# A change to a kernel

A Trainium2 kernel in raw Bass. Each change is traced through the code before it is run; then its result is given, and at the end why.

## The inputs

From the reference program:

~~~python
kernel_name = 'mk_metaformer_d2_conv_nchw128_r2_895375'
~~~

The reference program's inputs, by name, type and shape:

~~~text
x: float32 [8, 64, 112, 112]
L0_conv_wq: float32 [32, 64]
L0_conv_wk: float32 [32, 64]
L0_conv_wv: float32 [32, 64]
L0_conv_wo: float32 [64, 32]
L0_conv_bn_gamma: float32 [64]
L0_conv_bn_beta: float32 [64]
L0_conv_bn_mean: float32 [64]
L0_conv_bn_var: float32 [64]
L0_ffn_router_w: float32 [64, 8]
L0_ffn_router_b: float32 [8]
L0_ffn_expert_w: float32 [8, 64, 64]
L0_ffn_expert_b: float32 [8, 64]
L1_conv_pos: float32 [1, 64, 8, 8]
L1_conv_W_in: float32 [64, 256]
L1_conv_conv_w: float32 [128, 4]
L1_conv_conv_b: float32 [128]
L1_conv_W_xproj: float32 [128, 36]
L1_conv_W_dt: float32 [4, 128]
L1_conv_b_dt: float32 [128]
L1_conv_A_log: float32 [128, 16]
L1_conv_Dp: float32 [128]
L1_conv_W_out: float32 [128, 64]
L1_ffn_gate_w: float32 [32, 64]
L1_ffn_gate_b: float32 [32]
L1_ffn_weight1: float32 [32, 65, 256]
L1_ffn_weight2: float32 [32, 257, 64]
~~~

## The kernel

This version passes the check below. Parts that the changes do not touch are left out, as marked.

~~~python
from contextlib import ExitStack
import concourse.bass as bass
from concourse import mybir
F32 = mybir.dt.float32
BF16 = mybir.dt.bfloat16
U32 = mybir.dt.uint32
ALU = mybir.AluOpType
ACT = mybir.ActivationFunctionType
AX = mybir.AxisListType
P = 128
C = 64
WIN = 7
WT = WIN * WIN
WP = 64
NE = 8
WS = 8
ST = WS * WS
CONV = 4
NS = 16
RK = 4
DI = 128
EC = 32
HID = 256
TOPK = 8
BANK = 512
SLOTS = 2
RESET = 1.0e15
BIG = 1.0e30
UNIT = 16
TILES = 2 * UNIT
RA = 4
RH = 8
RC = 8
SMALL = 17
TAKEN = -3.0e38
def banks(n):
    return [(a, min(a + BANK, n)) for a in range(0, n, BANK)]
def program(nc, x, wq, wk, wv, wo, gamma, beta, mean, var, router_w, router_b, expert_w, expert_b,
            pos, w_in, conv_w, conv_b, w_xproj, w_dt, b_dt, a_log, d_skip, w_out,
            gate_w, gate_b, weight1, weight2, out, x2, x3, logits, tokens):
    B, _, H, W = x.shape
    HW = H * W
    NP = B // 2
    TA = WIN * W
    NWA = W // WIN
    SA = H // WIN
    TB = WS * W
    NWB = W // WS
    SB = H // WS
    NCH = TB // P
    def pairs(t):
        return t.rearrange("(k i) c h w -> k (i c) (h w)", i=2)
    x_v, out_v = pairs(x), pairs(out)
    with ExitStack() as top:
        def sbuf(name, shape, dt=F32, on=top):
            return on.enter_context(nc.sbuf_tensor(name, shape, dt))
        def psum(name, shape, dt=F32, on=top):
            return on.enter_context(nc.psum_tensor(name, shape, dt))
        phase_sems = []
        def new_sem(name, turn=0):
            handle = nc.alloc_semaphore(name=name)
            phase_sems.append(handle)
            if turn:
                nc.sync.sem_inc(handle, turn)
            return handle
        def end_phase():
            nc.clear_and_free_semaphores(phase_sems)
            phase_sems.clear()
            nc.all_engine_barrier()
        def new_sems(name, n=SLOTS, turn=0):
            return [new_sem(f"{name}{i}", turn) for i in range(n)]
        ident = sbuf("ident", [P, P])
        center = sbuf("center", [P, P])
# ... lines 74 to 101 left out
        w_exp = sbuf("w_exp", [P, NE // 2, C], on=own)
        b_exp = sbuf("b_exp", [2 * NE, P], on=own)
        with ExitStack() as st:
# ... lines 105 to 120 left out
            acts = new_sem("setup_acts")
            prods = new_sem("setup_prods")
            dves = new_sem("setup_dves")
            loads = []
            for i in range(2):
                c0 = C * i
                loads += [
                    (wq2[:, i, :], wq), (wv2[:, i, :], wv),
                    (w_router[c0:c0 + C, NE * i:NE * i + NE], router_w),
                    (w_exp[c0:c0 + C, :, :], expert_w.rearrange("(p e) d c -> e d p c", e=2)[i]),
                    (pos_t[c0:c0 + C, :], pos.rearrange("a c h w -> (a c) (h w)")),
                    (w_in_t[c0:c0 + C, :], w_in),
                    (w_gate[c0:c0 + C, EC * i:EC * i + EC], gate_w.rearrange("e c -> c e")),
                    (b_gate[EC * i:EC * i + EC, :], gate_b.rearrange("(e a) -> e a", a=1)),
                ]
                loads.append((b_exp[NE * i:NE * i + NE, c0:c0 + C], expert_b))
            for n, v in enumerate((gamma, beta, mean, var)):
                loads.append((bn_row[:, n, :], v.partition_broadcast(P)))
            for b in range(4):
                for m in range(4):
                    loads.append((decay[:, b, m:m + 1], a_log.rearrange("(b j) (m n) -> b m j n", j=32, n=4)[b, m]))
            loads += [
                (wk_t[:, :], wk), (wo_t[:, :], wo.rearrange("o m -> m o")),
                (b_router[:, :], router_b.partition_broadcast(P)),
                (taps[:, :, :].rearrange("p d k -> p (d k)"), conv_w.rearrange("d k -> (d k)").partition_broadcast(P)),
                (conv_bias[:, :], conv_b.rearrange("(c a) -> c a", a=1)),
                (wx2[:, 0:2 * NS], w_xproj[:, RK:]), (wx2[:, 2 * NS:], w_xproj[:, RK:]), (wx4[:, :], w_xproj[:, 0:RK].rearrange("d r -> r d")),
                (wdt[:, :], w_dt), (dt_bias[:, :], b_dt.rearrange("(c a) -> c a", a=1)),
                (skip_col[:, :], d_skip.rearrange("(c a) -> c a", a=1)),
                (w_out_t[:, :], w_out),
            ]
            with nc.Block() as block:
                @block.sync
                def _(sp):
                    sp.wait_ge(zeroed, 7)
                    for dst, src in loads:
                        with nc.allow_non_contiguous_dma(reason="small weights, once"):
                            sp.dma_start(dst, src).then_inc(loaded, 16)
                    sp.wait_ge(loaded, 16 * len(loads))
                @block.gpsimd
                def _(pool):
                    g = nc.gpsimd
                    n = [0]
                    def link(ins):
                        n[0] += 1
                        ins.then_inc(masks, 1)
                        pool.wait_ge(masks, n[0])
                    def mark(t, pattern, base=0):
                        link(g.affine_select(out=t, in_=t, compare_op=ALU.not_equal, fill=1.0, base=base,
                                             pattern=pattern, channel_multiplier=1))
# ... lines 171 to 181 left out
                def _(act):
                    act.wait_ge(zeroed, 10)
                    act.wait_ge(loaded, 16 * len(loads))
                    nc.scalar.activation(inv_row[:], bn_row[:, 3, :], ACT.Ln, bias=eps_bn[:]).then_inc(acts, 1)
                    act.wait_ge(acts, 1)
                    nc.scalar.activation(inv_row[:], inv_row[:], ACT.Exp, scale=-0.5).then_inc(acts, 1)
                    nc.scalar.activation(decay[:], decay[:], ACT.Exp).then_inc(acts, 1)
                @block.tensor
                def _(pe):
                    pe.wait_ge(loaded, 16 * len(loads))
                    nc.tensor.matmul(pq[:, 0:C], wq2[:].rearrange("m i c -> m (i c)"), wk_t[:],
                                     start=True, stop=True).then_inc(prods, 1)
                    nc.tensor.matmul(pv[:, 0:C], wv2[:].rearrange("m i c -> m (i c)"), wo_t[:],
                                     start=True, stop=True).then_inc(prods, 1)
                    nc.tensor.matmul(pd[:, 0:DI], wx4[:], wdt[:], start=True, stop=True).then_inc(prods, 1)
                @block.vector
                def _(dve):
# ... lines 199 to 209 left out
                    def link(ins):
                        n[0] += 1
                        ins.then_inc(dves, 1)
                        dve.wait_ge(dves, n[0])
# ... lines 214 to 232 left out
        def phase_a():
            HALF = SA // SLOTS
            with ExitStack() as st:
                def sb(name, shape, dt=F32):
                    return [sbuf(f"{name}{i}", shape, dt, st) for i in range(SLOTS)]
# ... lines 238 to 258 left out
                gates_d = nc.dram_tensor("d_gates", [SLOTS, 2 * NE, TA], F32, kind="Internal").ap()
                pa = [psum(f"a_pa{i}", [P, 2 * BANK], F32, st) for i in range(SLOTS)]
                pb = [psum(f"a_pb{i}", [P, 2 * BANK], F32, st) for i in range(SLOTS)]
                def sems(name, turn=1):
                    return new_sems("a_" + name, SLOTS, turn)
                pads_zero = new_sem("a_pads")
                x_loaded, stored = sems("loaded", 16), sems("stored", 16)
                xc_ready, sq_ready, var_ready, ln_ready, rstd_ready = (sems(n) for n in ("xc", "sq", "var", "ln", "rstd"))
                xw_ready = sems("xw", 2)
                t_ready, ts_ready, score_ready, max_ready, sub_ready, exp_ready, sum_ready, rec_ready, prob_ready = (
                    sems(n) for n in ("t", "ts", "score", "max", "sub", "exp", "sum", "rec", "prob"))
                tr_ready, pt_ready, v_ready, vw_ready, o_ready, x1_ready = (
                    sems(n) for n in ("tr", "pt", "v", "vw", "o", "x1"))
                xc2_ready, sq2_ready, var2_ready, ln2_ready, rstd2_ready, xn_ready = (
                    sems(n) for n in ("xc2_", "sq2_", "var2_", "ln2_", "rstd2_", "xn"))
                rout_ready, expl_ready, gtr_ready, gt_ready = (sems(n) for n in ("rout", "expl", "gtr", "gt"))
                small = sems("small", SMALL)
                xg_ready, copied, gates_stored = sems("xg", NE), sems("copied", 32), sems("gst", 16)
                gate_in = new_sems("a_gatein", NE, 16)
                acc_ready, res_ready = sems("acc"), sems("res")
                nc.all_engine_barrier()
                def win(t):
                    return t[:].rearrange("p (r w c) -> p r w c", r=WIN, c=WIN)
                def by_win(t):
                    return t[:, :, 0:WT].rearrange("p w (r c) -> p r w c", r=WIN)
                T = NP * HALF
                def halves(eng, half):
                    half(0, 1, None, None)
                    with eng.Fori(1, T) as it:
                        half(1, it, 0, it)
                        half(0, it + 1, 1, it)
                    half(1, T, 0, T)
                    half(None, None, 1, T)
                with nc.Block() as block:
                    @block.sync
                    def _(sp):
                        def load(s, k, j, it):
                            sp.wait_ge(x1_ready[s], it)
                            sp.dma_start(xt[s][:], x_v[k, :, bass.ds((j * SLOTS + s) * TA, TA)]).then_inc(x_loaded[s], 16)
                        def store(s, it):
                            sp.wait_ge(res_ready[s], it + 1)
                            sp.dma_start(x2[:, bass.ds(((it - 1) * SLOTS + s) * TA, TA)], res[s][:]).then_inc(stored[s], 16)
                        def copies(s, it):
                            sp.wait_ge(xn_ready[s], it + 1)
                            for i in range(2):
                                src = xn[s][C * i:C * i + C, :]
                                for e in range(2):
                                    sp.dma_start(xd[2 * s + i][C * e:C * e + C, :], src).then_inc(copied[s], 16)
                        def gates(m, im):
                            own_no, other_no = 16 * im + 16, im + m
                            if not isinstance(im, int):
                                own_no, other_no = sp.snap(own_no), sp.snap(other_no)
                            sp.wait_ge(gt_ready[m], im + 1)
                            sp.dma_start(gates_d[m], gt[m][:]).then_inc(gates_stored[m], 16)
                            sp.wait_ge(acc_ready[1 - m], other_no)
                            sp.wait_ge(gates_stored[m], own_no)
                            for x in range(NE):
                                r0 = NE * (x % 2) + 2 * (x // 2)
                                src = gates_d[m, r0:r0 + 2, :].unsqueeze(1).broadcast_to([2, C, TA])
                                sp.dma_start(xg[x][:], src).then_inc(gate_in[x], 16)
                        load(0, 0, 0, 1)
                        load(1, 0, 0, 1)
                        load(0, 0, 1, 2)
                        copies(0, 1)
                        gates(0, 1)
                        load(1, 0, 1, 2)
                        copies(1, 1)
                        store(0, 1)
# ... lines 327 to 346 left out
                            sp.wait_ge(stored[s], 16 * (T + 1))
                    @block.gpsimd
                    def _(pool):
                        for s in range(SLOTS):
                            nc.gpsimd.memset(xw[s][:], 0.0).then_inc(pads_zero, 1)
                            nc.gpsimd.memset(pr[s][:], 0.0).then_inc(pads_zero, 1)
                        def half(s, it, m, im):
                            if m is None:
                                return
                            pool.wait_ge(copied[m], 64 * im + 32)
                            for x in range(NE):
                                pool.wait_ge(gate_in[x], 32 * im + 16 * m)
                                nc.gpsimd.tensor_tensor(xg[x][:], xd[2 * m + x % 2][:], xg[x][:], ALU.mult).then_inc(xg_ready[m], 1)
                        halves(pool, half)
                    @block.scalar
                    def _(act):
                        a = nc.scalar.activation
                        def half(s, it, m, im):
                            if m is not None:
                                act.wait_ge(small[m], SMALL * im + 3)
                                a(ex[m][:], lg[m][:], ACT.Exp).then_inc(expl_ready[m], 1)
                            if s is not None:
                                act.wait_ge(xc_ready[s], it + 1)
                                a(sq[s][:], pa[s][:, 0:TA], ACT.Square).then_inc(sq_ready[s], 1)
                                act.wait_ge(var_ready[s], it + 1)
                                a(sq[s][:], pb[s][:, 0:TA], ACT.Ln, bias=eps_6[:]).then_inc(ln_ready[s], 1)
                                act.wait_ge(ln_ready[s], it + 1)
                                a(sq[s][:], sq[s][:], ACT.Exp, scale=-0.5).then_inc(rstd_ready[s], 1)
                            if m is not None:
                                act.wait_ge(gtr_ready[m], im + 1)
                                a(gt[m][:].rearrange("g (r w) -> g r w", r=WIN),
                                  pb[m][0:2 * NE, 0:WIN * P].rearrange("g (r w) -> g r w", r=WIN)[:, :, 0:W], ACT.Copy).then_inc(gt_ready[m], 1)
                            if s is not None:
                                act.wait_ge(t_ready[s], it + 1)
                                a(ts[s][:].rearrange("p w t -> p (w t)"), pb[s][:, 0:NWA * WP], ACT.Copy).then_inc(ts_ready[s], 1)
                                act.wait_ge(sub_ready[s], it + 1)
                                a(pr[s][:, :, 0:WT], pr[s][:, :, 0:WT], ACT.Exp).then_inc(exp_ready[s], 1)
                                act.wait_ge(tr_ready[s], it + 1)
                                a(pt[s][:].rearrange("p w t -> p (w t)"), pb[s][:, 0:NWA * WP], ACT.Copy).then_inc(pt_ready[s], 1)
                                act.wait_ge(xc2_ready[s], it + 1)
                                a(sq[s][:], pa[s][:, 0:TA], ACT.Square).then_inc(sq2_ready[s], 1)
                                act.wait_ge(var2_ready[s], it + 1)
                                a(sq[s][:], pb[s][:, 0:TA], ACT.Ln, bias=eps_bn[:]).then_inc(ln2_ready[s], 1)
                                act.wait_ge(ln2_ready[s], it + 1)
                                a(sq[s][:], sq[s][:], ACT.Exp, scale=-0.5).then_inc(rstd2_ready[s], 1)
# ... lines 392 to 395 left out
                    def _(dve):
# ... lines 397 to 399 left out
                        bias = b_router[0:W, :].unsqueeze(1).broadcast_to(shape)
                        def half(s, it, m, im):
                            if s is not None:
                                score = pa[s][:].rearrange("p (w t) -> p w t", t=WP)[:, :, 0:WT]
# ... lines 404 to 406 left out
                            def chain(n):
                                dve.wait_ge(small[m], SMALL * im + n)
                            if m is not None:
                                dve.wait_ge(rout_ready[m], im + 1)
                                v.tensor_tensor(lg[m][:], pa[m][0:W, 0:2 * WIN * NE].rearrange("p (r e) -> p r e", e=NE), bias,
                                                ALU.add).then_inc(small[m], 1)
# ... lines 413 to 421 left out
                                v.tensor_tensor(o1[m][:], cd[m][:], wide, ALU.is_equal).then_inc(small[m], 1)
                                dve.wait_ge(expl_ready[m], im + 1)
                                chain(6)
                                v.scalar_tensor_tensor(lg[m][:], o1[m][:], -BIG, lg[m][:], ALU.mult, ALU.add).then_inc(small[m], 1)
# ... lines 426 to 451 left out
                            if s is not None:
# ... lines 453 to 463 left out
                                v.tensor_tensor(vw[s][:], pa[s][:, 0:NWA * WP].rearrange("p (w t) -> p w t", t=P),
                                                shift[:].unsqueeze(1).broadcast_to([P, NWA // 2, P]), ALU.add).then_inc(vw_ready[s], 1)
                                dve.wait_ge(o_ready[s], it + 1)
                                v.tensor_tensor(win(x1[s]), by_win(pb[s][:].rearrange("p (w t) -> p w t", t=WP)), win(xt[s]),
                                                ALU.add).then_inc(x1_ready[s], 1)
                                dve.wait_ge(rstd2_ready[s], it + 1)
                                v.tensor_tensor(xn[s][:], pa[s][:, 0:TA], sq[s][:], ALU.mult).then_inc(xn_ready[s], 1)
                            if m is not None:
                                dve.wait_ge(acc_ready[m], im + 1)
                                dve.wait_ge(stored[m], 16 * im)
                                v.tensor_tensor(res[m][:], pa[m][:, 0:TA], x1[m][:], ALU.add).then_inc(res_ready[m], 1)
                        dve.wait_ge(pads_zero, 2 * SLOTS)
                        halves(dve, half)
                    @block.tensor
                    def _(pe):
                        mm = nc.tensor.matmul
                        def strip(dst, weight, src):
                            for a, b in banks(TA):
                                last = mm(dst[:, a:b], weight, src[:, a:b], start=True, stop=True)
                            return last
                        def half(s, it, m, im):
                            def experts(pair):
                                pe.wait_ge(xg_ready[m], NE * im + 2 * pair + 2)
                                for a, b in banks(TA):
                                    for i in range(2):
                                        mm(pa[m][C * i:C * i + C, a:b], w_exp[:, pair, :], xg[2 * pair + i][:, a:b],
                                           start=(pair == 0), stop=False)
                            if s is not None:
                                pe.wait_ge(x_loaded[s], 16 * it + 16)
                                pe.wait_ge(res_ready[s], it)
                                strip(pa[s], center[:], xt[s]).then_inc(xc_ready[s], 1)
                                pe.wait_ge(sq_ready[s], it + 1)
                                strip(pb[s], average[:], sq[s]).then_inc(var_ready[s], 1)
                            if m is not None:
                                pe.wait_ge(small[m], SMALL * im + SMALL)
                                for r in range(WIN):
                                    last = mm(pb[m][0:2 * NE, r * P:r * P + W], o1[m][:, 2 * r:2 * r + 2, :].rearrange("p i e -> p (i e)"),
                                              ident[0:W, 0:W], start=True, stop=True)
                                last.then_inc(gtr_ready[m], 1)
                            if s is not None:
                                pe.wait_ge(xw_ready[s], 2 * it + 2)
                                for a, b in banks(NWA * WP):
                                    last = mm(pb[s][:, a:b], w_qk[:], xw[s][:].rearrange("p w t -> p (w t)")[:, a:b],
                                              start=True, stop=True)
                                last.then_inc(t_ready[s], 1)
                                pe.wait_ge(pads_zero, 2 * SLOTS)
                                pe.wait_ge(ts_ready[s], it + 1)
                                for w in range(NWA):
                                    for i in range(2):
                                        r = slice(C * i, C * i + C)
                                        last = mm(pa[s][r, w * WP:w * WP + WT], ts[s][r, w, :], xw[s][r, w, 0:WT],
                                                  start=True, stop=True)
                                last.then_inc(score_ready[s], 1)
                            if m is not None:
                                experts(0)
# ... lines 519 to 538 left out
                                    for i in range(2):
                                        last = mm(pb[s][C * i:C * i + C, w * WP:w * WP + WT], vw[s][h, q, C * i:C * i + C],
                                                  pt[s][h, q, WP * i:WP * i + WT], start=True, stop=True)
                                last.then_inc(o_ready[s], 1)
                            if m is not None:
                                experts(2)
                            if s is not None:
                                pe.wait_ge(x1_ready[s], it + 1)
                                strip(pa[s], center[:], x1[s]).then_inc(xc2_ready[s], 1)
                                pe.wait_ge(sq2_ready[s], it + 1)
                                strip(pb[s], average[:], sq[s]).then_inc(var2_ready[s], 1)
                            if m is not None:
                                pe.wait_ge(gt_ready[m], im + 1)
                                experts(3)
                                for a, b in banks(TA):
                                    last = mm(pa[m][:, a:b], b_exp[:], gt[m][:, a:b], start=False, stop=True)
                                last.then_inc(acc_ready[m], 1)
                            if s is not None:
                                pe.wait_ge(xn_ready[s], it + 1)
                                for r in range(WIN):
                                    last = mm(pa[s][0:W, r * 2 * NE:(r + 1) * 2 * NE], xn[s][:, r * W:(r + 1) * W], w_router[:],
                                              start=True, stop=True)
                                last.then_inc(rout_ready[s], 1)
                        pe.wait_ge(pads_zero, 2 * SLOTS)
                        halves(pe, half)
        def phase_b():
            N = NP * SB
            HH = UNIT
            START = ("xc", "var", "conv", "z", "pre", "xp")
            EVEN = ("xc", "var", "conv", "pre", "xp", "z", "out")
            ODD = ("xc2", "var2", "conv", "pre", "xp", "z", "lgp", "tok")
            FINAL = ("out", "xc2", "var2", "lgp", "tok")
            NEXT = ("conv", "pre", "xp", "z")
            FIRST_TURN = [(0, n) for n in EVEN if n != "out"] + [(1, n) for n in NEXT]
            TURN = [(0, n) for n in EVEN] + [(1, n) for n in ODD]
            LAST_TURN = [(0, n) for n in NEXT + ("out",)] + [(1, n) for n in ("xc2", "var2", "lgp", "tok")]
            MIDDLE, FIRST, ALMOST, LAST = "middle", "first", "almost", "last"
            HALF = TB // 2
            SL = NWB * (CONV - 1 + ST)
            assert N >= 4
            def spot(i, name, it, kind):
                if kind == FIRST:
                    return len(START) + FIRST_TURN.index((i, name))
                if kind == LAST:
                    return len(START) + len(FIRST_TURN) + len(TURN) * (N - 2) + LAST_TURN.index((i, name))
                return len(TURN) * it + (len(START) + len(FIRST_TURN) - 2 * len(TURN) + TURN.index((i, name)))
            def spot_final(name):
                return len(START) + len(FIRST_TURN) + len(TURN) * (N - 2) + len(LAST_TURN) + FINAL.index(name)
            rows_d = nc.dram_tensor("d_rows", [2, 2 * NS, TB], F32, kind="Internal").ap()
            dt_d = nc.dram_tensor("d_dt", [2, P, TB], F32, kind="Internal").ap()
            dtu_d = nc.dram_tensor("d_dtu", [2, P, TB], F32, kind="Internal").ap()
            with ExitStack() as st:
                def sb(name, shape, dt=F32):
                    return sbuf("b_" + name, shape, dt, st)
                def ring(name, n):
                    return [sb(f"{name}{i}", [P, TB]) for i in range(n)]
                def sem(name, turn=1):
                    return new_sem("b_" + name, turn)
                def sems(name, n=2, turn=1):
                    return [sem(f"{name}{i}", turn) for i in range(n)]
                xt = sb("x", [P, TB])
# ... lines 600 to 635 left out
                pb_done, bt_spread, folded = (sem(n, 8) for n in ("pb", "spread", "fold"))
                sq2_ready, rstd2_ready, xl_ready = (sem(n) for n in ("sq2", "rstd2", "xl"))
                nc.all_engine_barrier()
                def win(t):
                    return t[:, 0:TB].rearrange("p (r w c) -> p r w c", r=WS, c=WS)
                def seqs(t):
                    return t[:, 0:TB].rearrange("p (w r c) -> p r w c", r=WS, c=WS)
                def half(t, k):
                    return t[:, HALF * k:HALF * k + HALF]
                def bank(t, k):
                    return t[:, BANK * k:BANK * k + HALF]
                def steps(t):
                    return t.rearrange("p (w t) -> p w t", t=ST)[:, :, 1:ST]
                tokens_v = tokens.rearrange("(i r p) c -> i p r c", i=2, p=P)
                def unit_no(i, it):
                    return it * 2 + i
                def tile_no(i, t, it):
                    return it * TILES + (UNIT * i + t + 1)
                def row_no(i, row, it):
                    return it * 8 + (4 * i + row + 1)
                def half_no(i, t, k, it):
                    return it * (2 * TILES) + (2 * UNIT * i + 2 * t + k + 1)
                def b_no(i, t, it):
                    return it * (TILES - 8) + ((UNIT - 4) * i + t - t // 4)
                def turns(unit):
                    def run(eng):
                        for i in range(2):
                            unit(i, 1, FIRST)
                        with eng.Fori(2, N - 1) as it:
                            for i in range(2):
                                unit(i, it, MIDDLE)
                        for it, kind in ((N - 1, ALMOST), (N, LAST)):
                            for i in range(2):
                                unit(i, it, kind)
                    return run
                with nc.Block() as block:
                    @block.sync
                    def _(sp):
                        def load_dts(b, par):
                            src = dt_d[par, 32 * b:32 * b + 32, :].unsqueeze(1).broadcast_to([32, 4, TB])
                            sp.dma_start(dts[b][:], src).then_inc(dts_in[b], 16)
                        def load_dus(b, par):
                            src = dtu_d[par, 32 * b:32 * b + 32, :].unsqueeze(1).broadcast_to([32, 4, TB])
                            sp.dma_start(dus[b][:], src).then_inc(dus_in[b], 16)
                        def load_bt(m, par):
                            src = rows_d[par, 4 * m:4 * m + 4, :].unsqueeze(0).broadcast_to([32, 4, TB])
                            sp.dma_start(bt[m % 2][:], src).then_inc(bt_in[m % 2], 16)
                        def load_ct(m, par):
                            src = rows_d[par, NS + 4 * m:NS + 4 * m + 4, :].unsqueeze(0).broadcast_to([32, 4, TB])
                            sp.dma_start(ct[m % 2][:], src).then_inc(ct_in[m % 2], 16)
                        def shift_seq(o):
                            sp.wait_ge(seq_ready, 2 * o + 1)
                            for i in range(2):
                                flat = seq[i][:].rearrange("p w t -> p (w t)")
                                sp.dma_start(flat[C * (1 - i):C * (1 - i) + C, 0:SL - 2],
                                             flat[C * i:C * i + C, 2:SL]).then_inc(shifted, 16)
                        def store_rows(par):
                            sp.dma_start(rows_d[par, :, :], rows[par][0:2 * NS, :]).then_inc(rows_stored[par], 16)
                        def store_dt(par, o):
                            sp.wait_ge(dt_ready, o)
                            sp.dma_start(dt_d[par, :, :], dtb[:]).then_inc(dt_stored[par], 16)
                        def store_dtu(par, o):
                            sp.wait_ge(dtu_ready, o)
                            sp.dma_start(dtu_d[par, :, :], soft[:]).then_inc(dtu_stored[par], 16)
                        def store_tokens(p):
                            for i in range(2):
                                sp.dma_start(tokens_v[i, :, bass.ds(p * NCH, NCH), :],
                                             tok[:].rearrange("p (n i c) -> p n i c", i=2, c=C)[:, :, i, :]).then_inc(tok_stored, 16)
                        def unit(i, it, kind):
# ... lines 705 to 709 left out
                            if i == 1 and kind in (FIRST, MIDDLE):
                                sp.dma_start(xt[:], x2[:, bass.ds((it + 1) * TB, TB)]).then_inc(x_loaded, 16)
                            if i == 0 and kind != FIRST:
                                sp.dma_start(xr[:], x2[:, bass.ds((it - 2) * TB, TB)]).then_inc(xr_loaded, 16)
# ... lines 714 to 751 left out
                            if i == 1 and kind != FIRST:
# ... lines 753 to 755 left out
                                store_tokens(it - 2)
                        sp.dma_start(xt[:], x2[:, 0:TB]).then_inc(x_loaded, 16)
                        sp.wait_ge(made, START.index("xc") + 2)
                        sp.dma_start(xt[:], x2[:, TB:2 * TB]).then_inc(x_loaded, 16)
                        shift_seq(1)
                        store_dt(0, 2)
# ... lines 762 to 784 left out
                    @block.gpsimd
                    def _(pool):
                        def products(j, o):
                            pool.wait_ge(l_ready, o)
                            nc.gpsimd.tensor_tensor(dtb[:], dtb[:], soft[:], ALU.add).then_inc(dt_ready, 1)
                            pool.wait_ge(dt_ready, o)
                            nc.gpsimd.tensor_tensor(soft[:], dtb[:], u[j][:], ALU.mult).then_inc(dtu_ready, 1)
                        def norm(c, o):
                            pool.wait_ge(rstd_ready, o + 1)
                            pool.wait_ge(moved, c + 2)
                            nc.gpsimd.tensor_tensor(xc[:], xc[:], sq[:], ALU.mult).then_inc(xn_ready, 1)
                        def final_norm(c, q):
                            pool.wait_ge(rstd2_ready, q + 1)
                            pool.wait_ge(moved, c + 2)
                            nc.gpsimd.tensor_tensor(xl[:], xl[:], sq2[:], ALU.mult).then_inc(xl_ready, 1)
                        def sequences(c, o, last):
                            pool.wait_ge(xn_ready, o + 1)
                            if c is not None:
                                pool.wait_ge(made, c + 2)
                                pool.wait_ge(hc_done, last)
                            for i in range(2):
                                q = slice(C * i, C * i + C)
                                if i:
                                    pool.wait_ge(seq_ready, 2 * o)
                                nc.gpsimd.tensor_tensor(seq[i][q, :, CONV - 1:].rearrange("p w (r c) -> p r w c", c=WS), win(xc)[q],
                                                        pos_t[q].rearrange("p (r c) -> p r c", c=WS).unsqueeze(2).broadcast_to([C, WS, NWB, WS]),
                                                        ALU.add).then_inc(seq_ready, 1)
                            pool.wait_ge(seq_ready, 2 * o + 1)
                        def inputs(i, m, it):
                            if m == 0:
                                pool.wait_ge(dus_in[0], 16 * unit_no(i, it))
                            pool.wait_ge(bt_in[m % 2], it * 64 + (32 * i + 16 * (m // 2)))
                            pool.wait_ge(folded, row_no(i, m, it) - 4)
                            nc.gpsimd.tensor_tensor(hh[4 * m][:], dus[0][:], bt[m % 2][:], ALU.mult).then_inc(pb_done, 1)
                        def unit(i, it, kind):
                            more = not (kind == LAST and i == 1)
                            for t in range(UNIT):
# ... lines 822 to 825 left out
                                if t % 4 == 0:
                                    pool.wait_ge(ct_in[t // 4 % 2], it * 64 + (32 * i + 16 * (t // 8)))
                                pool.wait_ge(h_done, half_no(i, t, 1, it))
                                nc.gpsimd.tensor_tensor(hh[t][:], hh[t][:], ct[t // 4 % 2][:], ALU.mult).then_inc(hc_done, 1)
# ... lines 830 to 850 left out
                        def move(c, dst, func=ACT.Copy, rows=P, **more):
                            act.wait_ge(made, c + 2)
                            a(dst, ww[0:rows, 0:TB], func, **more).then_inc(moved, 1)
                        def softplus_start(c):
                            act.wait_ge(made, c + 2)
                            a(soft[:], ww[:, 0:TB], ACT.Abs, bias=dt_bias[:]).then_inc(abs_ready, 1)
                            a(dtb[:], ww[:, 0:TB], ACT.Relu, bias=dt_bias[:]).then_inc(moved, 1)
                        def softplus_end(o):
                            act.wait_ge(abs_ready, o)
                            a(soft[:], soft[:], ACT.Exp, scale=-1.0).then_inc(e_ready, 1)
                            act.wait_ge(e_ready, o)
                            a(soft[:], soft[:], ACT.Ln, bias=one_col[:]).then_inc(l_ready, 1)
                        def norm_start(c, o):
                            act.wait_ge(seq_ready, 2 * o - 1)
                            act.wait_ge(made, c + 2)
                            a(sq[:], ww[:, 0:TB], ACT.Square).then_inc(sq_ready, 1)
                            a(xc[:], ww[:, 0:TB], ACT.Copy).then_inc(moved, 1)
                        def norm_end(c):
                            act.wait_ge(made, c + 2)
                            a(sq[:], ww[:, 0:TB], ACT.Ln, bias=eps_6[:]).then_inc(moved, 1)
                            act.wait_ge(moved, c + 2)
                            a(sq[:], sq[:], ACT.Exp, scale=-0.5).then_inc(rstd_ready, 1)
                        def final_start(c, o):
                            act.wait_ge(xl_ready, o)
                            act.wait_ge(made, c + 2)
                            a(sq2[:], ww[:, 0:TB], ACT.Square).then_inc(sq2_ready, 1)
                            a(xl[:], ww[:, 0:TB], ACT.Copy).then_inc(moved, 1)
                        def final_end(c):
                            act.wait_ge(made, c + 2)
                            a(sq2[:], ww[:, 0:TB], ACT.Ln, bias=eps_bn[:]).then_inc(moved, 1)
                            act.wait_ge(moved, c + 2)
                            a(sq2[:], sq2[:], ACT.Exp, scale=-0.5).then_inc(rstd2_ready, 1)
                        def silus(i, it, kind, o):
                            if kind == LAST and i == 1:
                                act.wait_ge(moved, spot(0, "z", it, kind) + 2)
                            else:
                                c = spot(i, "conv", it, kind)
                                act.wait_ge(skip_ready, o - 1)
                                move(c, u[1 - i][:], ACT.Silu, bias=conv_bias[:])
                                act.wait_ge(moved, c + 1)
                            a(gate[i][:], gate[i][:], ACT.Silu).then_inc(gate_ready, 1)
                            nc.scalar.preload_act_table_set("natural_log_exp_and_others")
# ... lines 893 to 953 left out
                        def inputs(t, i, it):
                            if t < 4:
                                dve.wait_ge(dus_in[t], 16 * unit_no(i, it))
                            if t % 4 == 1:
                                dve.wait_ge(bt_spread, row_no(i, t // 4, it))
                                dve.wait_ge(folded, row_no(i, t // 4, it) - 4)
                            v.tensor_tensor(hh[t][:], dus[t % 4][:], bb[:, 0:TB], ALU.mult).then_inc(b_done, 1)
                        def scan(t, i, it):
                            if t % 4:
                                dve.wait_ge(b_done, b_no(i, t, it))
                            else:
                                dve.wait_ge(pb_done, row_no(i, t // 4, it))
                            for k in range(2):
                                dve.wait_ge(a_done, half_no(i, t, k, it))
                                v.tensor_tensor_scan(half(hh[t], k), bank(aa, k), half(hh[t], k), 0.0,
                                                     ALU.mult, ALU.add).then_inc(h_done, 1)
                        def scan_before(t, i, it):
                            if t:
                                scan(t - 1, i, it)
                            elif i:
                                scan(UNIT - 1, 0, it)
                            else:
                                scan(UNIT - 1, 1, it - 1)
                        def gated(j, row, o):
                            dve.wait_ge(folded, row)
                            dve.wait_ge(gate_ready, o)
                            v.tensor_tensor(yz[j][:], yy[:, 0:TB], gate[j][:], ALU.mult).then_inc(yz_ready, 1)
                        def residual(c, q):
                            dve.wait_ge(made, c + 2)
                            dve.wait_ge(x3_stored, 16 * q)
                            dve.wait_ge(xr_loaded, 16 * q)
                            v.tensor_tensor(win(x3s), seqs(ww), win(xr), ALU.add).then_inc(moved, 1)
                        def unit(i, it, kind):
                            for t in range(UNIT):
                                if t % 4:
                                    inputs(t, i, it)
                                if not (kind == FIRST and i == 0 and t == 0):
                                    scan_before(t, i, it)
                                if t == 5 and not (kind == FIRST and i == 0):
                                    gated(1 - i, row_no(i, 0, it) - 1, unit_no(i, it) - 1)
                                if t == 14 and i == 0 and kind != FIRST:
                                    residual(spot(0, "out", it, kind), it - 1)
# ... lines 996 to 1003 left out
                        def strip(c, weight, src, rows=slice(0, P)):
                            pe.wait_ge(moved, c + 1)
                            for lo, hi in banks(TB):
                                last = mm(ww[rows, lo:hi], weight, src[:, lo:hi], start=True, stop=True)
                            last.then_inc(made, 1)
                        def windows(c, src, weights, shifts):
                            pe.wait_ge(moved, c + 1)
                            for lo, hi in banks(TB):
                                for n, (weight, shift) in enumerate(zip(weights, shifts)):
                                    last = mm(ww[:, lo:hi], weight, src[:, lo // ST:hi // ST, shift:shift + ST],
                                              start=(n == 0), stop=(n == len(weights) - 1))
                            last.then_inc(made, 1)
                        def conv(c, i, o):
                            pe.wait_ge(shifted, 32 * o)
                            windows(c, seq[i], [w_conv[:, i, k, :] for k in range(CONV // 2)], range(CONV // 2))
                        def gate_in(c, i):
                            windows(c, seq[i], [w_z[:, i, :]], [CONV - 1])
                        def norm_start(c, o):
                            pe.wait_ge(x_loaded, 16 * o)
                            strip(c, center[:], xt)
                        def norm_end(c, o):
                            pe.wait_ge(sq_ready, o + 1)
                            strip(c, average[:], sq)
                        def skip_start(i, o):
                            pe.wait_ge(yz_ready, o - 1)
                            for lo, hi in banks(TB):
                                last = mm(yy[:, lo:hi], skip[:], u[i][:, lo:hi], start=True, stop=False)
                            last.then_inc(skip_ready, 1)
                        def spread_row(row, i, it):
                            pe.wait_ge(b_done, b_no(i, 4 * row - 1, it) if row else b_no(i, UNIT - 1, it) - (UNIT - 4))
                            for k, (lo, hi) in enumerate(banks(TB)):
                                q = slice(2 * NS * k, 2 * NS * k + NS)
                                last = mm(bb[:, lo:hi], spread_b[q, row, :], rows[i][q, lo:hi], start=True, stop=True)
                            last.then_inc(bt_spread, 1)
                        def fold_row(row, done):
                            pe.wait_ge(hc_done, done)
                            for lo, hi in banks(TB):
                                for b in range(4):
                                    last = mm(yy[32 * b:32 * b + 32, lo:hi], fold[:], hh[4 * row + b][:, lo:hi],
                                              start=False, stop=(row == 3))
                            last.then_inc(folded, 1)
                        def out_proj(c, o):
                            pe.wait_ge(yz_ready, o)
                            pe.wait_ge(moved, c + 1)
                            for lo, hi in banks(TB):
                                for i in range(2):
                                    last = mm(ww[C * i:C * i + C, lo:hi], w_out_t[:], yz[i][:, lo:hi], start=True, stop=True)
                            last.then_inc(made, 1)
                        def final_start(c):
                            strip(c, center[:], x3s)
                        def final_end(c, q):
                            pe.wait_ge(sq2_ready, q + 1)
                            strip(c, average[:], sq2)
                        def final_products(c, q):
                            pe.wait_ge(xl_ready, q + 1)
                            strip(c, w_gate[:], xl, rows=slice(0, 2 * EC))
                        def transposes(c):
                            pe.wait_ge(moved, c + 1)
                            for n in range(NCH):
                                last = nc.tensor.transpose(ww[:, n * P:(n + 1) * P], xl[:, n * P:(n + 1) * P], ident[:])
                            last.then_inc(made, 1)
# ... lines 1065 to 1117 left out
        def phase_c():
            IMG = min(4, B)
            R = IMG * EC
            CK = TB if HW // TB % 2 == 0 else TB // 2
            NK = HW // CK
            with ExitStack() as st:
                def sb(name, shape, dt=F32):
                    return sbuf("c_" + name, shape, dt, st)
                def sem(name, turn=0):
                    return new_sem("c_" + name, turn)
# ... lines 1128 to 1162 left out
                DV = 6 + TOPK
# ... lines 1164 to 1199 left out
                        def _(pool):
                            pool.wait_ge(idx_ready, tile + 1)
                            for n in range(TOPK):
                                nc.gpsimd.indirect_dma_start(out=rows[:, n, :], out_offset=None, in_=tokens,
                                                             in_offset=bass.IndirectOffsetOnAxis(ap=idx[:, n:n + 1], axis=0)).then_inc(gathered, 16)
                        @block.scalar
                        def _(act):
                            a = nc.scalar.activation
                            act.wait_ge(neg_ready, tile + 1)
                            a(gt[:], lt[:], ACT.Exp, bias=neg[:], accum_out=tot[:]).then_inc(exp_ready, 1)
                            a(p8[:], top[:], ACT.Exp, bias=neg[:]).then_inc(e8_ready, 1)
                            act.wait_ge(h_ready, tile + 1)
                            a(hid[:].rearrange("p e b -> p (e b)"), ph[:, 0:2 * EC * IMG], ACT.Gelu).then_inc(gelu_ready, 1)
# ... lines 1213 to 1227 left out
                            def link(ins):
                                n[0] += 1
                                ins.then_inc(chain, 1)
                                dve.wait_ge(chain, n[0])
# ... lines 1232 to 1302 left out
_INS = ['x', 'L0_conv_wq', 'L0_conv_wk', 'L0_conv_wv', 'L0_conv_wo', 'L0_conv_bn_gamma', 'L0_conv_bn_beta',
# ... lines 1304 to 1307 left out
def kernel(**inputs):
# ... lines 1309 to 1313 left out
    args = [nc.dram_tensor(f"in_{name}", arrays[f"in_{name}"].shape, F32, kind="ExternalInput").ap() for name in _INS]
    b, c, h, w = arrays["in_x"].shape
    out = nc.dram_tensor("out", [b, c, h, w], F32, kind="ExternalOutput").ap()
    x2 = nc.dram_tensor("x2", [2 * c, b // 2 * h * w], F32, kind="Internal").ap()
    x3 = nc.dram_tensor("x3", [2 * c, b // 2 * h * w], F32, kind="Internal").ap()
    logits = nc.dram_tensor("logits", [2 * EC, b // 2 * h * w], F32, kind="Internal").ap()
    tokens = nc.dram_tensor("tokens", [b * h * w, C], F32, kind="Internal").ap()
# ... lines 1321 to 1324 left out
~~~

## The check

Each version is built for the chip and then run in the instruction-level simulator with its race detector on. The run must end, and the outputs must be finite and agree with the reference within bounds. A version can fail by a data race, a semaphore race, a deadlock, NaN or inf, wrong values, a read of memory that it has not written, or a refusal by the build. The simulator fills memory that was never written with NaN and refuses most reads of bytes that still belong to an earlier tile.

## Change 1, to the kernel above

~~~diff
--- before.py
+++ after.py
@@ -127,7 +127,7 @@
                 loads += [
                     (wq2[:, i, :], wq), (wv2[:, i, :], wv),
                     (w_router[c0:c0 + C, NE * i:NE * i + NE], router_w),
-                    (w_exp[c0:c0 + C, :, :], expert_w.rearrange("(p e) d c -> e d p c", e=2)[i]),
+                    (w_exp[:].rearrange("(d e) p c -> e d p c", e=2)[i], expert_w.rearrange("(p e) d c -> e d p c", e=2)[i]),
                     (pos_t[c0:c0 + C, :], pos.rearrange("a c h w -> (a c) (h w)")),
                     (w_in_t[c0:c0 + C, :], w_in),
                     (w_gate[c0:c0 + C, EC * i:EC * i + EC], gate_w.rearrange("e c -> c e")),
@@ -303,7 +303,7 @@
                             for i in range(2):
                                 src = xn[s][C * i:C * i + C, :]
                                 for e in range(2):
-                                    sp.dma_start(xd[2 * s + i][C * e:C * e + C, :], src).then_inc(copied[s], 16)
+                                    sp.dma_start(xd[2 * s + i][:].rearrange("(c e) t -> e c t", e=2)[e], src).then_inc(copied[s], 16)
                         def gates(m, im):
                             own_no, other_no = 16 * im + 16, im + m
                             if not isinstance(im, int):
@@ -314,7 +314,7 @@
                             sp.wait_ge(gates_stored[m], own_no)
                             for x in range(NE):
                                 r0 = NE * (x % 2) + 2 * (x // 2)
-                                src = gates_d[m, r0:r0 + 2, :].unsqueeze(1).broadcast_to([2, C, TA])
+                                src = gates_d[m, r0:r0 + 2, :].unsqueeze(0).broadcast_to([C, 2, TA])
                                 sp.dma_start(xg[x][:], src).then_inc(gate_in[x], 16)
                         load(0, 0, 0, 1)
                         load(1, 0, 0, 1)
@@ -482,6 +482,10 @@
                                 last = mm(dst[:, a:b], weight, src[:, a:b], start=True, stop=True)
                             return last
                         def half(s, it, m, im):
+                            def warm(n):
+                                if s is not None and m is not None:
+                                    for _ in range(n):
+                                        mm(pb[m][:, 0:BANK], center[:], xt[s][:, 0:BANK], start=True, stop=True)
                             def experts(pair):
                                 pe.wait_ge(xg_ready[m], NE * im + 2 * pair + 2)
                                 for a, b in banks(TA):
@@ -500,12 +504,15 @@
                                     last = mm(pb[m][0:2 * NE, r * P:r * P + W], o1[m][:, 2 * r:2 * r + 2, :].rearrange("p i e -> p (i e)"),
                                               ident[0:W, 0:W], start=True, stop=True)
                                 last.then_inc(gtr_ready[m], 1)
+                                pe.wait_ge(gt_ready[m], im + 1)
+                            warm(2)
                             if s is not None:
                                 pe.wait_ge(xw_ready[s], 2 * it + 2)
                                 for a, b in banks(NWA * WP):
                                     last = mm(pb[s][:, a:b], w_qk[:], xw[s][:].rearrange("p w t -> p (w t)")[:, a:b],
                                               start=True, stop=True)
                                 last.then_inc(t_ready[s], 1)
+                                warm(1)
                                 pe.wait_ge(pads_zero, 2 * SLOTS)
                                 pe.wait_ge(ts_ready[s], it + 1)
                                 for w in range(NWA):
@@ -545,14 +552,16 @@
                             if s is not None:
                                 pe.wait_ge(x1_ready[s], it + 1)
                                 strip(pa[s], center[:], x1[s]).then_inc(xc2_ready[s], 1)
+                            if m is not None:
+                                experts(3)
+                            if s is not None:
                                 pe.wait_ge(sq2_ready[s], it + 1)
                                 strip(pb[s], average[:], sq[s]).then_inc(var2_ready[s], 1)
                             if m is not None:
-                                pe.wait_ge(gt_ready[m], im + 1)
-                                experts(3)
                                 for a, b in banks(TA):
                                     last = mm(pa[m][:, a:b], b_exp[:], gt[m][:, a:b], start=False, stop=True)
                                 last.then_inc(acc_ready[m], 1)
+                            warm(1)
                             if s is not None:
                                 pe.wait_ge(xn_ready[s], it + 1)
                                 for r in range(WIN):
~~~

### Trace

**Step 1. The hunks in order.**
- Setup load list: the `w_exp` destination changes from `w_exp[c0:c0 + C, :, :]` to every second partition, view `(d e) p c -> e d p c`, index i.
- `copies`: the destination in `xd[2*s+i]` changes from a block of 64 partitions to every second partition. `copied[s]` still rises by 16 per DMA.
- `gates`: the source broadcast changes from `[2, C, TA]` to `[C, 2, TA]`, into `xg[x]`; the semaphore is `gate_in[x]`.
- PE `half`: new helper `warm(n)`, writing `pb[m][:, 0:BANK]` (PSUM bank 0 of `pb[m]`) and reading `center` and `xt[s][:, 0:BANK]`. It has no wait and no increment.
- PE: `pe.wait_ge(gt_ready[m], im + 1)` moves up behind the gate transposes. `warm(2)` follows, then `warm(1)` behind `t_ready`.
- PE: `experts(3)` moves ahead of the `sq2_ready` wait. The bias matmul stays behind the `var2` strip, and `warm(1)` follows `acc_ready`.

**Step 2. Do the three layouts still agree?**
`w_exp` partition 2d+e now holds expert 2p+e, input channel d. `xd[2s+i]` partition 2c+e holds channel c of image i, for both e. For `xg[x]`, source row (c, e) is gate row `r0 + e` with `r0 = 8*(x%2) + 2*(x//2)`, landing on partition 2c+e. For x = 5, i = 1 and pair = 2, so r0 = 12: image 1, experts 4 and 5, matching `w_exp[:, 2, :]`. The contraction sums the same 128 products in another order. `b_exp` and `gt` keep their layout. All 128 partitions of each tensor are covered by e = 0 and e = 1, so no byte is left unwritten.

**Step 3. Are the strided partition operands legal?**
Only DMAs use them, and the partition step sits in dim 0 of the access pattern (step 2 rows, count 64). The Trainium skill's DMA page objects to partition steps in later dims, which these destinations do not have; the one-row rule for dim 0 is for compute engines. The matmul reads `w_exp[:, pair, :]`, which steps one row. The 3-D source into the 2-D `xg[x][:]` has 128 × TA elements, as needed. The two `copies` DMAs of one image write disjoint partitions. This place closes.

**Step 4. Does the earlier `gt_ready` wait deadlock?**
Take `half(1, 1, 0, 1)`: s = 1, m = 0. PE issues `xc`, waits for `sq`, issues `var`, waits for `small[0]`, increments `gtr_ready[0]` to 2, then waits for `gt_ready[0] >= 2`. ACT before that copy needs `small[0]`, `xc_ready[1]` and `var_ready[1]`, all supplied by PE work already issued or by DVE, and its own `ln_ready`. ACT then passes `gtr_ready[0] >= 2` and copies. No item needed by ACT lies behind the new PE wait. In the last half (s None) the same holds with fewer items. There is no cycle here.

**Step 5. Does moving `experts(3)` deadlock?**
It waits for `xg_ready[0] >= 8*1 + 8 = 16`. Pool needs `copied[0] >= 96` and each `gate_in[x] >= 32`. SP `gates(0, 1)` waits for `gt_ready[0] >= 2`, `acc_ready[1] >= 1` (the initial turn) and `gates_stored[0] >= 32`. None depends on `var2` of slot 1. For `gates(1, it)` the wait is `acc_ready[0] >= it + 1`, given at the end of the half before. The steady order on SP is partly left out; the printed prologue shows `gates(0, 1)` ahead of `load(1, 0, 1, 2)` and `copies(1, 1)`. The bias matmul's read of `gt[m]` is covered by the earlier wait. The printed lines show no cycle.

**Step 6. Does `warm` collide on `pb[m]`?**
The last ACT read of `pb[0]` in half(0, 1) is the `Ln` behind `var2_ready`; PE passed `xn_ready[0]`, which follows `rstd2_ready`, so that read has ended. The DVE read for `x1` ended before `x1_ready`. In the next half the gate transposes write `pb[0]`, and ACT's copy reads it. `pe.wait_ge(gt_ready[m], im + 1)` stands before `warm(2)`, so that reader is finished too. Later in the half the printed `m` work uses `pa[m]`, not `pb[m]`; part of it is left out on DVE. The next half writes `pb[0]` by PE again, in issue order, and its reader waits for `var_ready`. On the PSUM side no conflict shows.

**Step 7. Does `warm` read `xt[s]` while it is stable?**
The writer is SP: `sp.wait_ge(x1_ready[s], it)` and then the DMA into `xt[s][:]`. The initial value of `x1_ready[s]` is 1. The load numbered 2 therefore starts once `x1_ready[1] >= 2`, set by the DVE add of `win(xt[s])` in half(1, 1).
`warm(2)` and the `warm(1)` after `t_ready` come before the PE work that sets `o_ready[1]`, and that DVE add waits for `o_ready[s] >= it + 1`. PE completes matmuls in program order, so these reads end before the add, and hence before the load. Those two calls close.

**Step 8. And the last `warm(1)`?**
In `half(1, 1, 0, 1)` PE first executes `pe.wait_ge(x1_ready[s], it + 1)`, that is `x1_ready[1] >= 2`. This is exactly the value that releases `load(1, 0, 1, 2)` on SP. PE then runs the `xc2` strip, `experts(3)`, the `sq2_ready` wait, the `var2` strip, the bias matmuls and finally `mm(pb[m][:, 0:BANK], center[:], xt[s][:, 0:BANK], ...)`.
SP, once past `gates(0, 1)`, waits only for `x1_ready[1] >= 2` and writes all of `xt[1]`. No semaphore from the last warm matmul, or from anything after it, reaches that load. In the other direction PE next waits for `x_loaded[1]` only in a later half, so the read is not ordered behind the DMA either.
Before the change the last readers of `xt[s]` were the `xc` strip and the DVE add, both ahead of `x1_ready`. The new read lies outside that protection. The overlap is columns 0 to 511 of `xt[1]`.

**Step 9. Does it recur, and does it alter values?**
A middle trip `half(0, it + 1, 1, it)` has the same shape with slot 0: the next load of slot 0 is released by `x1_ready[0]`, while the last `warm(1)` reads `xt[0]`. The warm result in `pb[m]` is overwritten by later `start=True` matmuls before any printed read, so values would stay right. The fault is the unordered access itself.

**Step 10. Forecast.**
Layouts, counts and the moved waits hold on the printed lines. The last `warm(1)` reads `xt[s]` with no order against SP's DMA into the same bytes, first in half(1, 1, 0, 1). That pair is unordered on every schedule, so the race detector is expected to report it there.

Verdict before the run: it fails with a data race (chance of passing: 4 in 100).

### Result

The version was refused by the build.

~~~text
AssertionError: Cannot rearrange SBTensorHandle or PSumTensorHandle across different partitions
  line 1330, in kernel: program(nc, *args, out, x2, x3, logits, tokens)
  line 130, in program: (w_exp[:].rearrange("(d e) p c -> e d p c", e=2)[i], expert_w.rearrange("(p e) d c -> e d p c", e=2)[i]),
~~~

## Trying a fix

The message refuses `w_exp[:].rearrange("(d e) p c -> e d p c", e=2)[i]`: line 130 of `program`, reached from line 1330, the `program` call in `kernel`. The view splits the 128 partitions of an SBUF tensor into d and e and puts e in front, so the split crosses partitions. Step 3 judged only the pattern after `[i]`, but the build stops at the rearrange itself. The change wrote the same form in `copies`, on `xd[2 * s + i][:]`, which the build had not reached. A repair can name partitions 2d+e directly, 64 of them, as a slice with step 2. That keeps the interleaved layout and every semaphore count. The last `warm(1)` also needs a source no DMA rewrites beside it; step 8 found that race.

~~~diff
--- before.py
+++ after.py
@@ -128,5 +128,5 @@
                     (wq2[:, i, :], wq), (wv2[:, i, :], wv),
                     (w_router[c0:c0 + C, NE * i:NE * i + NE], router_w),
-                    (w_exp[:].rearrange("(d e) p c -> e d p c", e=2)[i], expert_w.rearrange("(p e) d c -> e d p c", e=2)[i]),
+                    (w_exp[i:P:2, :, :], expert_w.rearrange("(p e) d c -> e d p c", e=2)[i]),
                     (pos_t[c0:c0 + C, :], pos.rearrange("a c h w -> (a c) (h w)")),
                     (w_in_t[c0:c0 + C, :], w_in),
@@ -304,5 +304,5 @@
                                 src = xn[s][C * i:C * i + C, :]
                                 for e in range(2):
-                                    sp.dma_start(xd[2 * s + i][:].rearrange("(c e) t -> e c t", e=2)[e], src).then_inc(copied[s], 16)
+                                    sp.dma_start(xd[2 * s + i][e:P:2, :], src).then_inc(copied[s], 16)
                         def gates(m, im):
                             own_no, other_no = 16 * im + 16, im + m
@@ -483,8 +483,8 @@
                             return last
                         def half(s, it, m, im):
-                            def warm(n):
+                            def warm(n, src=xt):
                                 if s is not None and m is not None:
                                     for _ in range(n):
-                                        mm(pb[m][:, 0:BANK], center[:], xt[s][:, 0:BANK], start=True, stop=True)
+                                        mm(pb[m][:, 0:BANK], center[:], src[s][:, 0:BANK], start=True, stop=True)
                             def experts(pair):
                                 pe.wait_ge(xg_ready[m], NE * im + 2 * pair + 2)
@@ -562,5 +562,5 @@
                                     last = mm(pa[m][:, a:b], b_exp[:], gt[m][:, a:b], start=False, stop=True)
                                 last.then_inc(acc_ready[m], 1)
-                            warm(1)
+                            warm(1, x1)
                             if s is not None:
                                 pe.wait_ge(xn_ready[s], it + 1)
~~~

Both slices keep 64 partitions and step dim 0 by two rows, so no rearrange crosses partitions and `copied` keeps its counts. `x1[s]` is ready before the last `warm`, and its next DVE write waits for a later `o_ready[s]`, behind that matmul. The new risk is whether the build takes a stepped partition slice and whether interleaved DMA writes count as disjoint. Left-out SP lines could hide another order. A pass is more likely than not. Chance of passing: 76 in 100.

The patched version passed the check.

The pass confirms that the build accepts these stepped partition slices as DMA destinations and that no race remains in the check; it was not run on a chip. The patch cures the refusal and keeps the interleaved layout, the counts and all the warm matmuls, giving up only `xt[s]` as the last one's source. The slices and the switch to `x1` ran together, so no run tested the `copies` line or the race alone.

## Why change 1 failed

The deciding rule comes from the message: the builder refuses a `rearrange` of an SBUF or PSUM handle that crosses partitions, before any index is applied to the result. The kernel before the change reached its partitions by slicing, `w_exp[c0:c0 + C, :, :]`, and its printed SBUF rearranges leave dim 0 whole. A slice with a step forms the same partition set without that call, and the passing run shows that the build takes it as a DMA destination.

On a chip. The build refuses this version, so no program exists and nothing reaches a chip.

The trace in hindsight. Step 3 is where the trace missed the refusal. It judged the resulting access pattern ("the partition step sits in dim 0 of the access pattern (step 2 rows, count 64)") and took for granted that the `rearrange` call would be accepted. The pattern it described was sound, as the passing slices bear out; the way to write it was not. The Trainium skill's DMA rule on later dims bears on the pattern, not on which views the builder will make. Step 10 inherited the gap, with "Layouts, counts and the moved waits hold on the printed lines".

Step 8's race on `xt[s]` was never reached by a run, since the build stopped first. Its argument stands on the printed lines: `load` waits only on `x1_ready[s]`, which is met before the last `warm(1)`. The patched version does not have it: that call reads `x1[s]`, whose next writer waits for `o_ready[s]`, which PE signals only later.

To carry over. When a change interleaves partitions, check whether a `rearrange` of an SBUF or PSUM handle crosses partitions, as one does that splits dim 0 and moves a part of it in front. The builder refuses such a call even where the pattern left after an index would be legal; do this before weighing any race.
